# A change to a kernel

A Trainium2 kernel in raw Bass. Each change is traced through the code before it is run; then its result is given, and at the end why.

## The inputs

From the reference program:

~~~python
kernel_name = 'mk_prb_d1_jaxref_r8_934f95'
_drawn_inputs = setup_inputs
def setup_inputs(seed: int=0):
    np.random.seed(seed)
    _w = jnp.asarray
    def _L0_attn_setup():
        import jax, jax.numpy as jnp
        import numpy as np
        D_MODEL, H, DK, DV = (128, 16, 64, 64)
        key = jax.random.key(seed)
        ks = jax.random.split(key, 9)
        s = lambda fan_in: 1.0 / np.sqrt(fan_in)
        return {'x': jax.random.normal(ks[0], (2, 256, D_MODEL), dtype=jnp.float32), 'Wq': jax.random.uniform(ks[1], (D_MODEL, H * DK), jnp.float32, -s(D_MODEL), s(D_MODEL)), 'bq': jax.random.uniform(ks[2], (H * DK,), jnp.float32, -s(D_MODEL), s(D_MODEL)), 'Wk': jax.random.uniform(ks[3], (D_MODEL, DK), jnp.float32, -s(D_MODEL), s(D_MODEL)), 'bk': jax.random.uniform(ks[4], (DK,), jnp.float32, -s(D_MODEL), s(D_MODEL)), 'Wv': jax.random.uniform(ks[5], (D_MODEL, DV), jnp.float32, -s(D_MODEL), s(D_MODEL)), 'bv': jax.random.uniform(ks[6], (DV,), jnp.float32, -s(D_MODEL), s(D_MODEL)), 'Wo': jax.random.uniform(ks[7], (H * DV, D_MODEL), jnp.float32, -s(H * DV), s(H * DV)), 'bo': jax.random.uniform(ks[8], (D_MODEL,), jnp.float32, -s(H * DV), s(H * DV))}
    _L0_attn_in = _L0_attn_setup()
    def _L0_ffn_setup():
        import jax, jax.numpy as jnp
        import numpy as np
        TOP_K = 2
        EPS = 1e-10
        key = jax.random.key(seed)
        k1, k2, k3, k4 = jax.random.split(key, 4)
        B, S, H, E = (4, 256, 128, 8)
        tokens = jax.random.normal(k1, (B, S, H), dtype=jnp.float32)
        router_w = jax.random.normal(k2, (E, H), dtype=jnp.float32) * (1.0 / np.sqrt(H))
        router_b = jax.random.normal(k3, (E,), dtype=jnp.float32) * 0.01
        expert_weights = jax.random.normal(k4, (E, H, H), dtype=jnp.float32) * (1.0 / np.sqrt(H))
        return {'tokens': tokens, 'router_w': router_w, 'router_b': router_b, 'expert_weights': expert_weights}
    _L0_ffn_in = _L0_ffn_setup()
    _d = {'L0_attn_x': _L0_attn_in['x'], 'L0_attn_Wq': _L0_attn_in['Wq'], 'L0_attn_bq': _L0_attn_in['bq'], 'L0_attn_Wk': _L0_attn_in['Wk'], 'L0_attn_bk': _L0_attn_in['bk'], 'L0_attn_Wv': _L0_attn_in['Wv'], 'L0_attn_bv': _L0_attn_in['bv'], 'L0_attn_Wo': _L0_attn_in['Wo'], 'L0_attn_bo': _L0_attn_in['bo'], 'L0_ffn_router_w': _L0_ffn_in['router_w'], 'L0_ffn_router_b': _L0_ffn_in['router_b'], 'L0_ffn_expert_weights': _L0_ffn_in['expert_weights']}
    _x0 = _d['L0_attn_x']
    _d['L0_attn_x'] = jax.random.normal(jax.random.fold_in(jax.random.key(seed), 1), (8, 512, 128), dtype=_x0.dtype)
    del _x0
    return _d
def setup_inputs(seed=0):
    import zlib
    import numpy as np
    out = dict(_drawn_inputs(seed))
    spreads = {}
    factors = {'L0_attn_Wq': 6.265,
     'L0_attn_bq': 8.0,
     'L0_attn_Wk': 6.35,
     'L0_attn_bk': 64.0,
     'L0_attn_Wv': 3.809,
     'L0_attn_bo': 3.744,
     'L0_attn_bv': 2.719}
    for name, (base, spread) in spreads.items():
        noise = np.random.default_rng([zlib.crc32(name.encode()), seed]).standard_normal(out[name].shape)
        drawn = base * np.exp(spread * noise) if base else spread * noise
        out[name] = jnp.asarray(drawn.astype(out[name].dtype))
    for name, factor in factors.items():
        out[name] = (out[name] * factor).astype(out[name].dtype)
    return out
~~~

## The kernel

This version passes the check below. Parts that the changes do not touch are left out, as marked.

~~~python
from contextlib import ExitStack
import concourse.bass as bass
from concourse import mybir
F32 = mybir.dt.float32
F32R = mybir.dt.float32r
F16 = mybir.dt.float16
I32 = mybir.dt.int32
ALU = mybir.AluOpType
ACT = mybir.ActivationFunctionType
AX = mybir.AxisListType
P = 128
B, S, D = 8, 512, 128
H, DK = 16, 64
EXPERTS = 8
T = S // P
PAIRS = H // 2
UNITS = B * H
HALF = EXPERTS // 2
VW = 2 * DK + 1
VS = VW + 1
OW = DK + 1
LN_EPS = 1e-5
MOE_EPS = 1e-10
RSQRT_MAGIC = 0x5F3759DF
NEWTON = 3
EXP_TOP = 8.0
LN_EXP_TOP = 2.0794415416798357
VALUE_TOP = 1024.0
SCALE = float(DK) ** -0.5
LN_STEPS = 3 + 3 * NEWTON
GATE_STEPS = 24
# ... lines 32 to 36 left out
WCOLS = WE0 + EXPERTS * D
BQ0, BK0, BV0, BO0 = 0, PAIRS, PAIRS + 1, PAIRS + 2
RB0 = BO0 + 1
RANK0 = RB0 + EXPERTS
CCOLS = RANK0 + EXPERTS
def live(b, h, ahead):
    return not isinstance(b, int) or 0 <= H * b + h + ahead < UNITS
def build(nc, x, weights, wo, columns, out):
    ctx = ExitStack()
    with ctx:
        def sb(name, shape, dt):
            return ctx.enter_context(nc.sbuf_tensor(name, shape, dt))
        def ps(name, shape, dt=F32):
            return ctx.enter_context(nc.psum_tensor(name, shape, dt))
        def sem(name):
            return ctx.enter_context(nc.semaphore(name))
        w_raw = sb("w_raw", [P, WCOLS], F32)
        w_hi = sb("w_hi", [P, WCOLS], F32R)
        w_lo = sb("w_lo", [P, WCOLS], F32R)
        wo_raw = sb("wo_raw", [P, PAIRS * D], F32)
        wo_hi = sb("wo_hi", [P, PAIRS * D], F32R)
        wo_lo = sb("wo_lo", [P, PAIRS * D], F32R)
        cols = sb("cols", [P, CCOLS], F32)
        ident = sb("ident", [P, P], F32)
# ... lines 61 to 65 left out
        half_bits = sb("half_bits", [P, B * T], I32)
        guess = sb("guess", [P, NEWTON + 1, B * T], I32)
        newton = sb("newton", [P, 2, B * T], F32)
        mean_cur = sb("mean_cur", [P, T], F32)
# ... lines 70 to 140 left out
        def over_batches(eng, body):
            body(0)
            with eng.Fori(1, B - 1) as b:
                body(b)
            body(B - 1)
        block = ctx.enter_context(nc.Block())
        @block.sync
        def _(sp):
# ... lines 149 to 157 left out
            def value(v):
                return v if isinstance(v, int) else sp.snap(v)
            def send_queries(j, p):
                n, m = p % 4, p % 2
                lows = value(j + 1)
                sp.wait_ge(q_lo_set, lows)
                for dst, src in ((q_full_even[0:DK, n, :], q_even[0:DK, n, :]),
                                 (q_full_even[DK:P, n, :], q_lo[0:DK, m, :]),
                                 (q_full_odd[0:DK, n, :], q_lo[DK:P, m, :]),
                                 (q_full_odd[DK:P, n, :], q_even[DK:P, n, :]),
                                 (q_odd[DK:P, n, :], q_even[DK:P, n, :])):
                    sp.dma_start(dst.bitcast(F32), src.bitcast(F32)).then_inc(q_full_in[m], 16)
            def send_shift(u, h):
                n = (h // 2) % 4
                made = value(u + 1)
                sp.wait_ge(shift_row_set, made)
                row = q_even[DK:DK + 1, n, :] if h % 2 == 0 else q_odd[0:1, n, :]
                sp.dma_start(row.bitcast(F32), shift_rows[:, h % 2, :].bitcast(F32)).then_inc(shift_in[h % 2], 16)
            def store(b):
                made, batch, column = value(b + 1), value(b), value(b * (T * D))
                sp.wait_ge(final_set, made)
                sp.dma_start(out[bass.ds(batch, 1)].rearrange("b (t p) d -> p (b t) d", p=P),
                             x_sb[:, bass.ds(column, T * D)].rearrange("p (t d) -> p t d", t=T)).then_inc(stored, 16)
            send_queries(0, 0)
            send_queries(1, 1)
            send_shift(0, 0)
            send_queries(2, 2)
            def body(b):
                for h in range(H):
                    if h == 6 and live(b, h, -H):
                        store(b - 1)
                    if live(b, h, 1):
                        send_shift(b * H + h + 1, h + 1)
                    if h % 2 == 0 and live(b, h, 4) and not (isinstance(b, int) and b == 0 and h == 0):
                        send_queries(b * PAIRS + h // 2 + 2, h // 2 + 2)
            over_batches(sp, body)
            store(B - 1)
            sp.wait_ge(stored, 16 * B)
        @block.gpsimd
        def _(pool):
            def constants(*fills):
                for n, (dst, number) in enumerate(fills):
                    nc.gpsimd.memset(dst, number).then_inc(consts_set, 1)
                    pool.wait_ge(consts_set, n + 1)
            constants((ident[:, :], 0.0), (k_lo_even[DK:P, :].bitcast(F32), 0.0), (k_lo_even[DK:DK + 1, :].bitcast(F32), 1.0),
                      (k_lo_odd[0:DK, :].bitcast(F32), 0.0), (k_lo_odd[0:1, :].bitcast(F32), 1.0),
                      (v_next[:, :], 1.0), (q_odd[0:DK, :, :].bitcast(F32), 0.0))
            nc.gpsimd.affine_select(out=ident[:, :], in_=ident[:, :], compare_op=ALU.not_equal, fill=1.0,
                                    base=0, pattern=[[-1, P]], channel_multiplier=1).then_inc(ident_set, 1)
            def low_exponentials(u, h, tt):
                pool.wait_ge(exp_set, u * T + (tt + 1))
                nc.gpsimd.tensor_tensor(e_lo[:, h % 4, tt, :], e_full[:, tt, :], e_hi[:, h % 4, tt, :],
                                        ALU.subtract).then_inc(e_lo_set, 1)
            def slot(b, h):
                for tt in range(T):
                    if live(b, h, 0):
                        low_exponentials(b * H + h, h, tt)
            def body(b):
                for h in range(H):
                    slot(b, h)
            over_batches(pool, body)
        @block.scalar
        def _(act):
            act.wait_ge(w_in, 16)
            nc.scalar.activation(w_hi[:, 0:WE0], w_raw[:, 0:WE0], ACT.Copy).then_inc(w_hi_set, 1)
            def xt_high(b):
                act.wait_ge(xt_up, b + 1)
                nc.scalar.activation(xt_hi[:, :], side_ps[:, :], ACT.Copy).then_inc(xt_hi_set, 1)
            def k_high(b):
                act.wait_ge(k_up, b + 1)
                nc.scalar.activation(k_hi_next[:, :], side_ps[:, :], ACT.Identity,
                                     bias=cols[:, BK0:BK0 + 1]).then_inc(k_hi_next_set, 1)
            def k_current(b, half):
                if live(b, 0, -H):
                    act.wait_ge(scores_up, b * (H * T) + (2 * half - 2))
                act.wait_ge(k_hi_next_set, b + 1)
                keys = slice(half * (S // 2), (half + 1) * (S // 2))
                nc.scalar.activation(k_hi[:, keys], k_hi_next[:, keys].bitcast(F32), ACT.Copy).then_inc(k_hi_set, 1)
            def v_transposed(b):
                act.wait_ge(v_up, b + 1)
                nc.scalar.activation(v_t[:, :], side_ps[:, :], ACT.Identity,
                                     bias=cols[:, BV0:BV0 + 1]).then_inc(v_t_set, 1)
            def v_high(b):
                act.wait_ge(vt_up, b + 1)
                nc.scalar.activation(v_next[:, :].rearrange("p (t c) -> p t c", t=T)[:, :, DK:2 * DK],
                                     side_ps[:, :].rearrange("p (t c) -> p t c", t=T)[:, :, 0:DK],
                                     ACT.Copy).then_inc(v_hi_set, 1)
            def v_unit_current(b):
                if live(b, 0, -H):
                    act.wait_ge(ot_lo_set, b * PAIRS)
                act.wait_ge(v_scaled_set, b + 1)
                nc.scalar.activation(v_unit[:, :], v_unit_next[:, :], ACT.Copy).then_inc(v_unit_set, 1)
            def exp_logits(b):
                act.wait_ge(shifted_set, b + 1)
                nc.scalar.activation(probs[:, 0, :, :], logits[:, 1, :, :], ACT.Exp).then_inc(exp_logits_set, 1)
            def q_high(j, p):
                act.wait_ge(q_up, j + 1)
                nc.scalar.activation(q_even[:, p % 4, :], work_ps[:, :], ACT.Identity,
                                     bias=cols[:, BQ0 + p % PAIRS:BQ0 + p % PAIRS + 1]).then_inc(q_hi_set, 1)
            def exponentials(u, h, tt):
                act.wait_ge(scores_up, u * T + (tt + 1))
                nc.scalar.activation(e_hi[:, h % 4, tt, :], score_ps[:, tt % 2, :], ACT.Exp,
                                     scale=SCALE)
                if not (isinstance(u, int) and u == 0):
                    act.wait_ge(e_lo_set, u * T + (tt - T + 1))
                nc.scalar.activation(e_full[:, tt, :], score_ps[:, tt % 2, :], ACT.Exp,
                                     scale=SCALE).then_inc(exp_set, 1)
            def out_transposed(j, p, b):
                act.wait_ge(ot_up, j + 1)
                if p == 0:
                    act.wait_ge(v_unit_set, b + 1)
                nc.scalar.activation(ot_hi[:, p % 2, :], work_ps[:, :], ACT.Copy,
                                     scale=v_unit[:, 0:1]).then_inc(ot_hi_set, 1)
            def attention_out(b):
                act.wait_ge(wo_up, b + 1)
                nc.scalar.activation(attn_t[:, :], attn_ps[:, :], ACT.Identity,
                                     bias=cols[:, BO0:BO0 + 1]).then_inc(attn_set, 1)
            act.wait_ge(cols_in, 16)
            xt_high(0)
            q_high(0, 0)
            k_high(0)
            k_current(0, 0)
            k_current(0, 1)
            q_high(1, 1)
            v_transposed(0)
            exp_logits(0)
            act.wait_ge(consts_set, 6)
            v_high(0)
            q_high(2, 2)
            act.wait_ge(experts_in, 16)
            nc.scalar.activation(w_hi[:, WE0:], w_raw[:, WE0:], ACT.Copy).then_inc(w_hi_set, 1)
            def slot(b, h):
                u = b * H + h
                for tt in range(T):
                    if live(b, h, 0):
                        exponentials(u, h, tt)
                    if tt % 2 == 1 and h == 15 and live(b, h, 1):
                        k_current(b + 1, tt // 2)
                    if tt == 0 and h == 4 and live(b, h, 0):
                        v_unit_current(b)
                    if tt == 3 and h == 0 and isinstance(b, int) and b == 0:
                        act.wait_ge(wo_in, 16)
                        nc.scalar.activation(wo_hi[:, :], wo_raw[:, :], ACT.Copy).then_inc(wo_hi_set, 1)
                    if h % 2 == 1 and tt == 3 and live(b, h, 5):
                        p = (h + 1) // 2 + 2
                        q_high(b * PAIRS + p, p)
                    if tt == 2:
                        if h == 10 and live(b, h, H):
                            xt_high(b + 1)
                        if h == 12 and live(b, h, H):
                            k_high(b + 1)
                        if h == 13 and live(b, h, H):
                            v_transposed(b + 1)
                        if h == 14 and live(b, h, H):
                            v_high(b + 1)
                        if h % 2 == 0 and live(b, h, -4):
                            out_transposed(b * PAIRS + (h - 4) // 2, (h - 4) // 2, b)
                    if tt == 3:
                        if h == 3 and live(b, h, -H):
                            attention_out(b - 1)
                        if h == 11 and live(b, h, H):
                            exp_logits(b + 1)
            def body(b):
                for h in range(H):
                    slot(b, h)
            over_batches(act, body)
            for h in range(H, H + 4):
                slot(B - 1, h)
            attention_out(B - 1)
        @block.tensor
        def _(pe):
            work, side = [None], [None]
            def take(bank, next_reader, value):
                if bank[0] is not None:
                    pe.wait_ge(*bank[0])
                bank[0] = (next_reader, value)
            def product(dst, stationary, moving, sem_):
                (s_hi, s_lo), (m_hi, m_lo) = stationary, moving
                nc.tensor.matmul(dst, s_hi, m_hi, start=True, stop=False)
                nc.tensor.matmul(dst, s_hi, m_lo, start=False, stop=False)
                last = nc.tensor.matmul(dst, s_lo, m_hi, start=False, stop=True)
                if sem_ is not None:
                    last.then_inc(sem_, 1)
            def weight(a, n):
                return w_hi[:, a:a + n], w_lo[:, a:a + n]
            def tokens(a, n):
                return xt_hi[:, a:a + n], xt_lo[:, a:a + n]
            def transpose_xn(b):
                take(side, xt_lo_set, b + 1)
                pe.wait_ge(xn_set, b + 1)
                for t in range(T):
                    last = nc.tensor.transpose(side_ps[:, t * P:(t + 1) * P], xn[:, t, :], ident[:, :])
                last.then_inc(xt_up, 1)
            def project_k(b):
                take(side, k_lo_next_set, b + 1)
                pe.wait_ge(xt_hi_set, b + 1)
                pe.wait_ge(xt_lo_set, b + 1)
                product(side_ps[:, :], weight(KK0, 2 * DK), tokens(0, S), k_up)
            def project_v(b):
                take(side, v_t_set, b + 1)
                product(side_ps[:, :], weight(VV0, 2 * DK), tokens(0, S), v_up)
            def transpose_v(b):
                take(side, v_next_set, b + 1)
                pe.wait_ge(v_scaled_set, b + 1)
                for t in range(T):
                    last = nc.tensor.transpose(side_ps[:, t * P:(t + 1) * P], v_scaled[:, t * P:(t + 1) * P],
                                               ident[:, :])
                last.then_inc(vt_up, 1)
            def route(b):
                take(side, logits_set, b + 1)
                pe.wait_ge(xt_hi_set, b + 1)
                pe.wait_ge(xt_lo_set, b + 1)
                for t in range(T):
                    product(side_ps[:, t * EXPERTS:(t + 1) * EXPERTS], tokens(t * P, P), weight(RT0, EXPERTS),
                            router_up if t == T - 1 else None)
            def project_q(j, p, b_next):
                take(work, q_lo_set, j + 1)
                if p == PAIRS:
                    pe.wait_ge(xt_hi_set, b_next + 1)
                    pe.wait_ge(xt_lo_set, b_next + 1)
                elif isinstance(j, int) and j == 0:
                    pe.wait_ge(xt_hi_set, 1)
                    pe.wait_ge(xt_lo_set, 1)
                product(work_ps[:, :], weight(WQ0 + (p % PAIRS) * P, P), tokens(0, S), q_up)
            def experts(b, item):
                t, half = item // 2, item % 2
                if isinstance(b, int) and b == 0 and item == 0:
                    pe.wait_ge(w_hi_set, 2)
                    pe.wait_ge(w_lo_set, 2)
                take(side, experts_step, (b * (2 * T) + (item + 1)) * HALF)
                product(side_ps[:, :], tokens(t * P, P), weight(WE0 + half * S, S), experts_up)
            def maxima(u, h, st):
                j2 = (h // 2) % 2
                if st == 0:
                    pe.wait_ge(q_full_in[j2], q_full_value(u, h))
                if not (isinstance(u, int) and u * T + st < 2):
                    pe.wait_ge(max_set, u * T + (st - 1))
                q = q_full_even if h % 2 == 0 else q_full_odd
                k = k_hi_next if h % H < 4 else k_hi
                nc.tensor.matmul(max_ps[:, st % 2, :], q[:, (h // 2) % 4, st * P:(st + 1) * P], k[:, :],
                                 start=True, stop=True).then_inc(max_up, 1)
            def q_full_value(u, h):
                return (u - h % 4) * 20 + 80
            def shift_row(u, h):
                take(side, shift_row_set, u + 1)
                pe.wait_ge(max_set, u * T + T)
                nc.tensor.transpose(side_ps[0:T, 0:P], neg_max[:, h % 4, :], ident[:, :]).then_inc(shift_up, 1)
            def scores(u, h, tt):
                if tt == 0:
                    pe.wait_ge(shift_in[h % 2], (u - h % 2) * 8 + 16)
                if not (isinstance(u, int) and u * T + tt < 2):
                    pe.wait_ge(exp_set, u * T + (tt - 1))
                n, keys = (h // 2) % 4, slice(tt * P, (tt + 1) * P)
                full, high, low = ((q_full_even, q_even, k_lo_even) if h % 2 == 0 else (q_full_odd, q_odd, k_lo_odd))
                nc.tensor.matmul(score_ps[:, tt % 2, :], k_hi[:, keys], full[:, n, :], start=True, stop=False)
                nc.tensor.matmul(score_ps[:, tt % 2, :], low[:, keys], high[:, n, :],
                                 start=False, stop=True).then_inc(scores_up, 1)
            def weighted_values(u, h, st):
                if st == 0:
                    pe.wait_ge(e_lo_set, u * T + T)
                    if not (isinstance(u, int) and u == 0):
                        pe.wait_ge(o_pair_set, u)
                queries = slice(st * P, (st + 1) * P)
                for tt in range(T):
                    v_lo = v_cur[:, tt * VS:tt * VS + DK]
                    v_hi = v_cur[:, tt * VS + DK:tt * VS + VW]
                    high, low = e_hi[:, h % 4, tt, queries], e_lo[:, h % 4, tt, queries]
                    nc.tensor.matmul(pv_ps[:, st, :], high, v_hi, start=(tt == 0), stop=False)
                    nc.tensor.matmul(pv_ps[:, st, 0:DK], high, v_lo, start=False, stop=False)
                    last = nc.tensor.matmul(pv_ps[:, st, :], low, v_hi, start=False, stop=(tt == T - 1))
                if st == T - 1:
                    last.then_inc(pv_up, 1)
            def transpose_out(j, p):
                take(work, ot_lo_set, j + 1)
                pe.wait_ge(o_pair_set, j * 2 + 2)
                for t in range(T):
                    last = nc.tensor.transpose(work_ps[:, t * P:(t + 1) * P], o_pair[:, p % 2, t, :], ident[:, :])
                last.then_inc(ot_up, 1)
            def project_out(b, j, p):
                if p == 0:
                    if live(b, 0, -H):
                        pe.wait_ge(attn_set, b)
                    else:
                        pe.wait_ge(wo_lo_set, 1)
                pe.wait_ge(ot_lo_set, j + 1)
                w, n = slice(p * D, (p + 1) * D), p % 2
                nc.tensor.matmul(attn_ps[:, :], wo_hi[:, w], ot_hi[:, n, :], start=(p == 0), stop=False)
                nc.tensor.matmul(attn_ps[:, :], wo_hi[:, w], ot_lo[:, n, :], start=False, stop=False)
                last = nc.tensor.matmul(attn_ps[:, :], wo_lo[:, w], ot_hi[:, n, :],
                                        start=False, stop=(p == PAIRS - 1))
                if p == PAIRS - 1:
                    last.then_inc(wo_up, 1)
            def transpose_final(b):
                take(work, final_set, b + 1)
                pe.wait_ge(attn_set, b + 1)
                for t in range(T):
                    last = nc.tensor.transpose(work_ps[:, t * P:(t + 1) * P], attn_t[:, t * P:(t + 1) * P],
                                               ident[:, :])
                last.then_inc(final_up, 1)
# ... lines 457 to 459 left out
            pe.wait_ge(w_lo_set, 1)
            project_q(0, 0, 0)
            project_k(0)
            project_q(1, 1, 0)
            project_v(0)
            route(0)
            transpose_v(0)
            project_q(2, 2, 0)
            pe.wait_ge(k_hi_next_set, 1)
            for st in range(T):
                maxima(0, 0, st)
            shift_row(0, 0)
            for st in range(T):
                maxima(1, 1, st)
            def slot(b, h):
                u = b * H + h
                if h == 2 and live(b, h, 0):
                    pe.wait_ge(v_cur_set, b + 1)
                if h == 14 and live(b, h, 2):
                    pe.wait_ge(k_hi_next_set, b + 2)
                for tt in range(T):
                    if h == 0 and tt % 2 == 0:
                        pe.wait_ge(k_hi_set, b * 2 + (tt // 2 + 1))
                        pe.wait_ge(k_lo_set, b * 2 + (tt // 2 + 1))
                    if live(b, h, 0):
                        scores(u, h, tt)
                    if tt == 1 and live(b, h, 1):
                        shift_row(u + 1, h + 1)
                    if live(b, h, -2):
                        for st in ((), (0, 1), (), (2, 3))[tt]:
                            weighted_values(u - 2, h - 2, st)
                    if live(b, h, 2):
                        maxima(u + 2, h + 2, tt)
                    if tt == 1 and h == 5 and live(b, h, -H):
                        transpose_final(b - 1)
                    if tt == 2:
                        if 2 <= h < 2 + EXPERTS and live(b, h, 0):
                            experts(b, h - 2)
                        if h == 10 and live(b, h, H):
                            transpose_xn(b + 1)
                        if h == 11 and live(b, h, H):
                            route(b + 1)
                        if h == 12 and live(b, h, H):
                            project_k(b + 1)
                        if h == 13 and live(b, h, H):
                            project_v(b + 1)
                        if h == 14 and live(b, h, H):
                            transpose_v(b + 1)
                        if h % 2 == 0 and live(b, h, -4):
                            transpose_out(b * PAIRS + (h - 4) // 2, (h - 4) // 2)
                    if tt == 2 and h % 2 == 1 and live(b, h, -5):
                        p = (h - 5) // 2
                        project_out(b if p >= 0 else b - 1, b * PAIRS + p, p % PAIRS)
                    if h % 2 == 1 and tt == 3 and live(b, h, 5):
                        p = (h + 1) // 2 + 2
                        project_q(b * PAIRS + p, p, b + 1)
            def body(b):
                if isinstance(b, int) and b == 0:
                    work[0], side[0] = (q_lo_set, 3), (shift_row_set, 1)
                else:
                    work[0], side[0] = (q_lo_set, b * PAIRS + 3), (shift_row_set, b * H + 1)
                for h in range(H):
                    slot(b, h)
            over_batches(pe, body)
            for h in range(H, H + 4):
                slot(B - 1, h)
            transpose_final(B - 1)
        @block.vector
        def _(dve):
            gate = [0, 0]
            def step(ins):
                gate[1] += 1
                ins.then_inc(gate_step, 1)
                dve.wait_ge(gate_step, gate[0] * GATE_STEPS + gate[1])
            def begin(b, done):
                gate[:] = b, done
            def wide(a):
                return a.rearrange("p (t o) -> p t o", o=1).broadcast_to([P, T, EXPERTS])
            def ln_statistics(tiles):
                for t in tiles:
                    last = nc.vector.bn_stats(stats[:, t, :], x_sb[:, t * D:(t + 1) * D])
                last.then_inc(stats_set, 1)
            def ln_moments(n, tiles):
                dve.wait_ge(stats_set, n + 1)
                for t in tiles:
                    last = nc.vector.bn_aggr(moments[:, t, :], stats[:, t, :])
                last.then_inc(moments_set, 1)
            def ln_guess(n, tiles, groups):
                first = n * LN_STEPS
                dve.wait_ge(moments_set, groups)
                a = slice(tiles[0], tiles[-1] + 1)
                nc.vector.tensor_copy(mean[:, a], moments[:, a, 0])
                nc.vector.tensor_scalar(var_eps[:, a], moments[:, a, 1], LN_EPS, None, ALU.add).then_inc(ln_step, 1)
                dve.wait_ge(ln_step, first + 1)
                nc.vector.tensor_scalar(half_bits[:, a], var_eps[:, a].bitcast(I32), 1, None,
                                        ALU.arith_shift_right).then_inc(ln_step, 1)
                dve.wait_ge(ln_step, first + 2)
                nc.vector.tensor_scalar(guess[:, 0, a], half_bits[:, a], -1.0, float(RSQRT_MAGIC), ALU.mult,
                                        ALU.add).then_inc(ln_step, 1)
            def ln_newton(n, tiles, i):
                first = n * LN_STEPS + 3 * i + 3
                dve.wait_ge(ln_step, first)
                a = slice(tiles[0], tiles[-1] + 1)
                y, y_next = guess[:, i, a].bitcast(F32), guess[:, i + 1, a].bitcast(F32)
                nc.vector.tensor_tensor(newton[:, 0, a], y, y, ALU.mult).then_inc(ln_step, 1)
                dve.wait_ge(ln_step, first + 1)
                nc.vector.scalar_tensor_tensor(out=newton[:, 1, a], in0=newton[:, 0, a], scalar=-0.5,
                                               in1=var_eps[:, a], op0=ALU.mult, op1=ALU.mult).then_inc(ln_step, 1)
                dve.wait_ge(ln_step, first + 2)
                nc.vector.scalar_tensor_tensor(out=y_next, in0=newton[:, 1, a], scalar=1.5, in1=y,
                                               op0=ALU.add, op1=ALU.mult).then_inc(ln_step, 1)
            def ln_to_come(h, tt):
                every = range(T, B * T)
                if tt == 3 and h < B - 1:
                    if h == 0:
                        dve.wait_ge(x_rest_in, 16 * (B - 1))
                    ln_statistics(range((h + 1) * T, (h + 2) * T))
                if tt == 2 and 1 <= h < B:
                    ln_moments(h, range(h * T, (h + 1) * T))
                if tt == 3 and h == B - 1:
                    ln_guess(1, every, B)
                if (h, tt) in ((B, 0), (B, 1), (B, 2)):
                    ln_newton(1, every, tt)
            def normalise(b, tiles):
                if tiles[0] == 0:
                    if isinstance(b, int) and b < 2:
                        dve.wait_ge(ln_step, (b + 1) * LN_STEPS)
                    if isinstance(b, int):
                        tokens = slice(b * T, (b + 1) * T)
                    else:
                        tokens = bass.ds(b * T, T)
                    nc.vector.tensor_copy(mean_cur[:, :], mean[:, tokens])
                    nc.vector.tensor_copy(inv_cur[:, :],
                                          guess[:, NEWTON, tokens].bitcast(F32)).then_inc(ln_cur_set, 1)
                    dve.wait_ge(ln_cur_set, b + 1)
                for t in tiles:
                    last = nc.vector.tensor_scalar(xn[:, t, :], x_sb[:, bass.ds((b * T + t) * D, D)],
                                                   mean_cur[:, t:t + 1], inv_cur[:, t:t + 1], ALU.subtract, ALU.mult)
                if t == T - 1:
                    last.then_inc(xn_set, 1)
            def low_weights(n, a, z):
                dve.wait_ge(w_hi_set, n)
                nc.vector.tensor_tensor(w_lo[:, a:z], w_raw[:, a:z], w_hi[:, a:z].bitcast(F32),
                                        ALU.subtract).then_inc(w_lo_set, 1)
            def xt_low(b):
                dve.wait_ge(xt_hi_set, b + 1)
                nc.vector.tensor_tensor(xt_lo[:, :], side_ps[:, :], xt_hi[:, :].bitcast(F32),
                                        ALU.subtract).then_inc(xt_lo_set, 1)
            def k_low(b):
                dve.wait_ge(k_hi_next_set, b + 1)
                nc.vector.scalar_tensor_tensor(out=k_lo_next[:, :], in0=side_ps[:, :], scalar=cols[:, BK0:BK0 + 1],
                                               in1=k_hi_next[:, :].bitcast(F32), op0=ALU.add,
                                               op1=ALU.subtract).then_inc(k_lo_next_set, 1)
            def k_current(b, half):
                if live(b, 0, -H):
                    dve.wait_ge(scores_up, b * (H * T) + (2 * half - 2))
                dve.wait_ge(k_lo_next_set, b + 1)
                keys = slice(half * (S // 2), (half + 1) * (S // 2))
                nc.vector.tensor_copy(k_lo_even[0:DK, keys], k_lo_next[0:DK, keys].bitcast(F32))
                nc.vector.tensor_copy(k_lo_odd[DK:P, keys], k_lo_next[DK:P, keys].bitcast(F32)).then_inc(k_lo_set, 1)
# ... lines 620 to 631 left out
            def v_low(b):
                dve.wait_ge(v_hi_set, b + 1)
                nxt = v_next[:, :].rearrange("p (t c) -> p t c", t=T)
                nc.vector.tensor_tensor(nxt[:, :, 0:DK],
                                        side_ps[:, :].rearrange("p (t c) -> p t c", t=T)[:, :, 0:DK],
                                        nxt[:, :, DK:2 * DK], ALU.subtract).then_inc(v_next_set, 1)
# ... lines 638 to 641 left out
            def shift_logits(b):
                dve.wait_ge(router_up, b + 1)
                bias = cols[:, RB0:RB0 + EXPERTS].rearrange("p (o e) -> p o e", o=1).broadcast_to([P, T, EXPERTS])
                nc.vector.tensor_tensor(logits[:, 0, :, :],
                                        side_ps[:, 0:T * EXPERTS].rearrange("p (t e) -> p t e", t=T),
                                        bias, ALU.add).then_inc(logits_set, 1)
                dve.wait_ge(logits_set, b + 1)
                gate[:] = b, 0
                step(nc.vector.tensor_reduce(small[:, 0, :], logits[:, 0, :, :], AX.X, ALU.max))
                nc.vector.tensor_tensor(logits[:, 1, :, :], logits[:, 0, :, :], wide(small[:, 0, :]),
                                        ALU.subtract).then_inc(shifted_set, 1)
            def row(i):
                return small[:, i, :]
# ... lines 655 to 679 left out
            def gates_chosen(b):
                begin(b, 13)
                choose(1, probs[:, 2, :, :], row(5))
# ... lines 683 to 695 left out
            def gates_spread(b):
# ... lines 697 to 703 left out
                assert gate[1] == GATE_STEPS, gate
            def experts(b, item, few):
                t, half = item // 2, item % 2
                if few[0] == 0:
                    dve.wait_ge(experts_up, b * (2 * T) + (item + 1))
                acc = x_sb[:, bass.ds((b * T + t) * D, D)]
                for e in few:
                    done = (b * (2 * T) + item) * HALF + e
                    if not (isinstance(done, int) and done == 0):
                        dve.wait_ge(experts_step, done)
                    nc.vector.scalar_tensor_tensor(
                        out=acc, in0=side_ps[:, e * D:(e + 1) * D],
                        scalar=gates[:, t, half * HALF + e:half * HALF + e + 1],
                        in1=acc, op0=ALU.mult, op1=ALU.add).then_inc(experts_step, 1)
            def q_low(j, p):
                dve.wait_ge(q_hi_set, j + 1)
                nc.vector.scalar_tensor_tensor(out=q_lo[:, p % 2, :], in0=work_ps[:, :],
                                               scalar=cols[:, BQ0 + p % PAIRS:BQ0 + p % PAIRS + 1],
                                               in1=q_even[:, p % 4, :].bitcast(F32), op0=ALU.add,
                                               op1=ALU.subtract).then_inc(q_lo_set, 1)
            def maxima(u, h, st):
                dve.wait_ge(max_up, u * T + (st + 1))
                nc.vector.tensor_reduce(neg_max[:, h % 4, st:st + 1], max_ps[:, st % 2, :], AX.X, ALU.max,
                                        negate=True).then_inc(max_set, 1)
            def shift_row(u, h):
                dve.wait_ge(shift_up, u + 1)
                nc.vector.tensor_scalar(shift_rows[:, h % 2, :], side_ps[0:T, 0:P], LN_EXP_TOP / SCALE, None,
                                        ALU.add).then_inc(shift_row_set, 1)
# ... lines 732 to 735 left out
            def normalise_out(u, h):
                dve.wait_ge(recip_set, u + 1)
                head = slice((h % 2) * DK, (h % 2) * DK + DK)
                r = recip[:, h % 2, :].rearrange("p (t o) -> p t o", o=1).broadcast_to([P, T, DK])
                nc.vector.tensor_tensor(o_pair[:, (h // 2) % 2, :, head], pv_ps[:, :, 0:DK], r,
                                        ALU.mult).then_inc(o_pair_set, 1)
            def ot_low(j, p):
                dve.wait_ge(ot_hi_set, j + 1)
                nc.vector.scalar_tensor_tensor(out=ot_lo[:, p % 2, :], in0=work_ps[:, :], scalar=v_unit[:, 0:1],
                                               in1=ot_hi[:, p % 2, :].bitcast(F32), op0=ALU.mult,
                                               op1=ALU.subtract).then_inc(ot_lo_set, 1)
            def final(b):
                dve.wait_ge(final_up, b + 1)
                acc = x_sb[:, bass.ds(b * (T * D), T * D)]
                nc.vector.tensor_tensor(acc, work_ps[:, :], acc, ALU.add).then_inc(final_set, 1)
            dve.wait_ge(x_in, 16)
            ln_statistics(range(T))
            ln_moments(0, range(T))
            ln_guess(0, range(T), 1)
            for i in range(NEWTON):
                ln_newton(0, range(T), i)
            normalise(0, range(T))
            low_weights(1, 0, WE0)
            dve.wait_ge(cols_in, 16)
# ... lines 760 to 763 left out
            dve.wait_ge(rank_set, 1)
            xt_low(0)
            q_low(0, 0)
            k_low(0)
            k_current(0, 0)
            k_current(0, 1)
            q_low(1, 1)
            scale_v(0)
            shift_logits(0)
            v_low(0)
            gates_softmax(0)
            gates_first(0)
            for st in range(T):
                maxima(0, 0, st)
            shift_row(0, 0)
            q_low(2, 2)
            for st in range(T):
                maxima(1, 1, st)
            low_weights(2, WE0, WCOLS)
            gates_second(0)
            gates_chosen(0)
            gate_pieces = (gates_softmax, gates_first, gates_second, gates_chosen, gates_weights, gates_factor,
                           gates_spread)
            pieces_at = {(12, 3): 0, (13, 3): 1, (14, 3): 2, (15, 3): 3, (0, 2): 4, (0, 3): 5, (1, 2): 6}
            def slot(b, h):
                u = b * H + h
                if h == 2 and live(b, h, 0):
                    v_current(b)
                item = h - 2
                if live(b, h, -3):
                    invert_denominators(u - 3, h - 3)
                if 0 < item <= 2 * T and live(b, h, 0):
                    experts(b, item - 1, (3,))
                if live(b, h, -3):
                    normalise_out(u - 3, h - 3)
                for tt in range(T):
                    if tt == 1:
                        if live(b, h, 1):
                            shift_row(u + 1, h + 1)
                        if h % 2 == 0 and live(b, h, 4) and not (isinstance(b, int) and b == 0 and h == 0):
                            q_low(b * PAIRS + h // 2 + 2, h // 2 + 2)
                        if h % 2 == 1 and live(b, h, -5):
                            ot_low(b * PAIRS + (h - 5) // 2, (h - 5) // 2)
                    if tt == 3:
                        if 0 <= item < 2 * T and live(b, h, 0):
                            experts(b, item, (2,))
                        if h == 10 and live(b, h, H):
                            xt_low(b + 1)
                        if h == 12 and live(b, h, H):
                            k_low(b + 1)
                        if h == 14 and live(b, h, H):
                            v_low(b + 1)
                        if h == 8 and live(b, h, H):
                            normalise(b + 1, range(0, T // 2))
                        if h == 9 and live(b, h, H):
                            normalise(b + 1, range(T // 2, T))
                        if h == 15 and live(b, h, 1):
                            k_current(b + 1, 0)
                    if isinstance(b, int) and b == 0:
                        ln_to_come(h, tt)
                        if (h, tt) == (2, 1):
                            dve.wait_ge(wo_hi_set, 1)
                            nc.vector.tensor_tensor(wo_lo[:, :], wo_raw[:, :], wo_hi[:, :].bitcast(F32),
                                                    ALU.subtract).then_inc(wo_lo_set, 1)
                    if (h, tt) in pieces_at and live(b, h, H if h >= 12 else 0):
                        gate_pieces[pieces_at[h, tt]](b + 1 if h >= 12 else b)
                    if live(b, h, 2):
                        maxima(u + 2, h + 2, tt)
                    if tt == 1 and h == 5 and live(b, h, -H):
                        final(b - 1)
                    if tt == 0 and h == 14 and live(b, h, H):
                        scale_v(b + 1)
                    if tt == 2:
                        if 0 <= item < 2 * T and live(b, h, 0):
                            experts(b, item, (0, 1))
                        if h == 11 and live(b, h, H):
                            shift_logits(b + 1)
                    if tt == 3 and h == 15 and live(b, h, 1):
                        k_current(b + 1, 1)
            def body(b):
                for h in range(H):
                    slot(b, h)
            over_batches(dve, body)
            for h in range(H, H + 4):
                slot(B - 1, h)
            final(B - 1)
_OUT = (B, S, D)
def kernel(**inputs):
    import numpy as np
    import concourse.bacc as bacc
    from concourse.bass_utils import run_bass_kernel_spmd
    g = {k.removeprefix("L0_attn_").removeprefix("L0_ffn_"): np.asarray(v) for k, v in inputs.items()}
    weights = np.concatenate([g["Wk"], g["Wk"], g["Wv"], g["Wv"], g["router_w"].T, g["Wq"],
                              g["expert_weights"].transpose(1, 0, 2).reshape(D, EXPERTS * D)], axis=1)
    wo = g["Wo"].reshape(PAIRS, P, D).transpose(1, 0, 2).reshape(P, PAIRS * D)
    columns = np.concatenate([
        g["bq"].reshape(PAIRS, P).T, np.tile(g["bk"], 2)[:, None], np.tile(g["bv"], 2)[:, None], g["bo"][:, None],
# ... lines 861 to 865 left out
    args = [nc.dram_tensor(f"in_{n}", a.shape, F32, kind="ExternalInput").ap() for n, a in arrays.items()]
    args.append(nc.dram_tensor("out_0", _OUT, F32, kind="ExternalOutput").ap())
# ... lines 868 to 871 left out
~~~

## The check

Each version is built for the chip and then run in the instruction-level simulator with its race detector on. The run must end, and the outputs must be finite and agree with the reference within bounds. A version can fail by a data race, a semaphore race, a deadlock, NaN or inf, wrong values, a read of memory that it has not written, or a refusal by the build. The simulator fills memory that was never written with NaN and refuses most reads of bytes that still belong to an earlier tile.

## Change 1, to the kernel above

~~~diff
--- before.py
+++ after.py
@@ -184,12 +184,13 @@
             send_queries(2, 2)
             def body(b):
                 for h in range(H):
-                    if h == 6 and live(b, h, -H):
+                    if h == 7 and live(b, h, -H):
                         store(b - 1)
                     if live(b, h, 1):
                         send_shift(b * H + h + 1, h + 1)
-                    if h % 2 == 0 and live(b, h, 4) and not (isinstance(b, int) and b == 0 and h == 0):
-                        send_queries(b * PAIRS + h // 2 + 2, h // 2 + 2)
+                    if h % 2 == 1 and live(b, h, 5):
+                        p = (h + 1) // 2 + 2
+                        send_queries(b * PAIRS + p, p)
             over_batches(sp, body)
             store(B - 1)
             sp.wait_ge(stored, 16 * B)
@@ -298,30 +299,30 @@
                     if tt == 3 and h == 0 and isinstance(b, int) and b == 0:
                         act.wait_ge(wo_in, 16)
                         nc.scalar.activation(wo_hi[:, :], wo_raw[:, :], ACT.Copy).then_inc(wo_hi_set, 1)
-                    if h % 2 == 1 and tt == 3 and live(b, h, 5):
+                    if h % 2 == 1 and tt == 0 and live(b, h, 5):
                         p = (h + 1) // 2 + 2
                         q_high(b * PAIRS + p, p)
                     if tt == 2:
-                        if h == 10 and live(b, h, H):
+                        if h == 9 and live(b, h, H):
                             xt_high(b + 1)
+                        if h == 11 and live(b, h, H):
+                            k_high(b + 1)
                         if h == 12 and live(b, h, H):
-                            k_high(b + 1)
+                            v_transposed(b + 1)
                         if h == 13 and live(b, h, H):
-                            v_transposed(b + 1)
-                        if h == 14 and live(b, h, H):
                             v_high(b + 1)
                         if h % 2 == 0 and live(b, h, -4):
                             out_transposed(b * PAIRS + (h - 4) // 2, (h - 4) // 2, b)
                     if tt == 3:
-                        if h == 3 and live(b, h, -H):
+                        if h == 4 and live(b, h, -H):
                             attention_out(b - 1)
-                        if h == 11 and live(b, h, H):
+                        if h == 10 and live(b, h, H):
                             exp_logits(b + 1)
             def body(b):
                 for h in range(H):
                     slot(b, h)
             over_batches(act, body)
-            for h in range(H, H + 4):
+            for h in range(H, H + 5):
                 slot(B - 1, h)
             attention_out(B - 1)
         @block.tensor
@@ -490,29 +491,30 @@
                             weighted_values(u - 2, h - 2, st)
                     if live(b, h, 2):
                         maxima(u + 2, h + 2, tt)
-                    if tt == 1 and h == 5 and live(b, h, -H):
-                        transpose_final(b - 1)
                     if tt == 2:
                         if 2 <= h < 2 + EXPERTS and live(b, h, 0):
                             experts(b, h - 2)
+                        if h == 9 and live(b, h, H):
+                            transpose_xn(b + 1)
                         if h == 10 and live(b, h, H):
-                            transpose_xn(b + 1)
+                            route(b + 1)
                         if h == 11 and live(b, h, H):
-                            route(b + 1)
+                            project_k(b + 1)
                         if h == 12 and live(b, h, H):
-                            project_k(b + 1)
+                            project_v(b + 1)
                         if h == 13 and live(b, h, H):
-                            project_v(b + 1)
-                        if h == 14 and live(b, h, H):
                             transpose_v(b + 1)
                         if h % 2 == 0 and live(b, h, -4):
                             transpose_out(b * PAIRS + (h - 4) // 2, (h - 4) // 2)
-                    if tt == 2 and h % 2 == 1 and live(b, h, -5):
-                        p = (h - 5) // 2
-                        project_out(b if p >= 0 else b - 1, b * PAIRS + p, p % PAIRS)
-                    if h % 2 == 1 and tt == 3 and live(b, h, 5):
-                        p = (h + 1) // 2 + 2
-                        project_q(b * PAIRS + p, p, b + 1)
+                    if tt == 0:
+                        if h % 2 == 0 and live(b, h, -6):
+                            p = (h - 6) // 2
+                            project_out(b if p >= 0 else b - 1, b * PAIRS + p, p % PAIRS)
+                        if h == 6 and live(b, h, -H):
+                            transpose_final(b - 1)
+                        if h % 2 == 1 and live(b, h, 5):
+                            p = (h + 1) // 2 + 2
+                            project_q(b * PAIRS + p, p, b + 1)
             def body(b):
                 if isinstance(b, int) and b == 0:
                     work[0], side[0] = (q_lo_set, 3), (shift_row_set, 1)
@@ -521,7 +523,7 @@
                 for h in range(H):
                     slot(b, h)
             over_batches(pe, body)
-            for h in range(H, H + 4):
+            for h in range(H, H + 5):
                 slot(B - 1, h)
             transpose_final(B - 1)
         @block.vector
@@ -570,15 +572,17 @@
                                                op0=ALU.add, op1=ALU.mult).then_inc(ln_step, 1)
             def ln_to_come(h, tt):
                 every = range(T, B * T)
-                if tt == 3 and h < B - 1:
-                    if h == 0:
+                n = 2 * h + (tt + 1) // 2
+                if tt % 2 == 1 and n < B:
+                    if n == 1:
                         dve.wait_ge(x_rest_in, 16 * (B - 1))
-                    ln_statistics(range((h + 1) * T, (h + 2) * T))
-                if tt == 2 and 1 <= h < B:
-                    ln_moments(h, range(h * T, (h + 1) * T))
-                if tt == 3 and h == B - 1:
+                    ln_statistics(range(n * T, (n + 1) * T))
+                n = 2 * h + tt // 2 - 1
+                if tt % 2 == 0 and 1 <= n < B:
+                    ln_moments(n, range(n * T, (n + 1) * T))
+                if (h, tt) == (5, 3):
                     ln_guess(1, every, B)
-                if (h, tt) in ((B, 0), (B, 1), (B, 2)):
+                if h == 6 and tt < NEWTON:
                     ln_newton(1, every, tt)
             def normalise(b, tiles):
                 if tiles[0] == 0:
@@ -784,7 +788,7 @@
             gates_chosen(0)
             gate_pieces = (gates_softmax, gates_first, gates_second, gates_chosen, gates_weights, gates_factor,
                            gates_spread)
-            pieces_at = {(12, 3): 0, (13, 3): 1, (14, 3): 2, (15, 3): 3, (0, 2): 4, (0, 3): 5, (1, 2): 6}
+            pieces_at = {(11, 1): 0, (12, 1): 1, (14, 1): 2, (15, 1): 3, (0, 1): 4, (1, 1): 5, (1, 3): 6}
             def slot(b, h):
                 u = b * H + h
                 if h == 2 and live(b, h, 0):
@@ -797,25 +801,25 @@
                 if live(b, h, -3):
                     normalise_out(u - 3, h - 3)
                 for tt in range(T):
-                    if tt == 1:
-                        if live(b, h, 1):
-                            shift_row(u + 1, h + 1)
-                        if h % 2 == 0 and live(b, h, 4) and not (isinstance(b, int) and b == 0 and h == 0):
-                            q_low(b * PAIRS + h // 2 + 2, h // 2 + 2)
-                        if h % 2 == 1 and live(b, h, -5):
-                            ot_low(b * PAIRS + (h - 5) // 2, (h - 5) // 2)
+                    if tt == 1 and live(b, h, 1):
+                        shift_row(u + 1, h + 1)
+                    if tt == 2 and h % 2 == 1 and live(b, h, 5):
+                        p = (h + 1) // 2 + 2
+                        q_low(b * PAIRS + p, p)
                     if tt == 3:
                         if 0 <= item < 2 * T and live(b, h, 0):
                             experts(b, item, (2,))
-                        if h == 10 and live(b, h, H):
+                        if h % 2 == 0 and live(b, h, -4):
+                            ot_low(b * PAIRS + (h - 4) // 2, (h - 4) // 2)
+                        if h == 9 and live(b, h, H):
                             xt_low(b + 1)
-                        if h == 12 and live(b, h, H):
+                        if h == 11 and live(b, h, H):
                             k_low(b + 1)
-                        if h == 14 and live(b, h, H):
+                        if h == 13 and live(b, h, H):
                             v_low(b + 1)
+                        if h == 7 and live(b, h, H):
+                            normalise(b + 1, range(0, T // 2))
                         if h == 8 and live(b, h, H):
-                            normalise(b + 1, range(0, T // 2))
-                        if h == 9 and live(b, h, H):
                             normalise(b + 1, range(T // 2, T))
                         if h == 15 and live(b, h, 1):
                             k_current(b + 1, 0)
@@ -825,18 +829,18 @@
                             dve.wait_ge(wo_hi_set, 1)
                             nc.vector.tensor_tensor(wo_lo[:, :], wo_raw[:, :], wo_hi[:, :].bitcast(F32),
                                                     ALU.subtract).then_inc(wo_lo_set, 1)
-                    if (h, tt) in pieces_at and live(b, h, H if h >= 12 else 0):
-                        gate_pieces[pieces_at[h, tt]](b + 1 if h >= 12 else b)
+                    if (h, tt) in pieces_at and live(b, h, H if h > 1 else 0):
+                        gate_pieces[pieces_at[h, tt]](b + 1 if h > 1 else b)
                     if live(b, h, 2):
                         maxima(u + 2, h + 2, tt)
-                    if tt == 1 and h == 5 and live(b, h, -H):
+                    if tt == 0 and h == 6 and live(b, h, -H):
                         final(b - 1)
-                    if tt == 0 and h == 14 and live(b, h, H):
+                    if tt == 0 and h == 13 and live(b, h, H):
                         scale_v(b + 1)
                     if tt == 2:
                         if 0 <= item < 2 * T and live(b, h, 0):
                             experts(b, item, (0, 1))
-                        if h == 11 and live(b, h, H):
+                        if h == 10 and live(b, h, H):
                             shift_logits(b + 1)
                     if tt == 3 and h == 15 and live(b, h, 1):
                         k_current(b + 1, 1)
~~~

### Trace

1. Hunks, in order.
- SP: `store(b - 1)` moves from h 6 to 7. `send_queries` moves from even h to odd h, with p = (h+1)//2+2. It touches q_full_*, q_odd, q_full_in[m] and q_lo_set.
- ACT: `q_high` moves from tt 3 to tt 0 of odd h. `xt_high`, `k_high`, `v_transposed` and `v_high` go to h 9, 11, 12, 13. `attention_out` goes to h 4 and `exp_logits` to h 10. The tail gains slot 20.
- PE: `transpose_xn`, `route`, `project_k`, `project_v` and `transpose_v` go to h 9 to 13, all on side_ps. `project_out` goes to even h, tt 0, p = (h-6)//2. `transpose_final` goes to h 6, and `project_q` to tt 0. The tail gains slot 20.
- DVE: the `ln_to_come` schedule, `pieces_at`, `q_low` (odd h, tt 2), `ot_low` (even h, tt 3), `xt_low`, `k_low`, `v_low` (h 9, 11, 13, tt 3), `normalise` (h 7, 8), `final` (h 6, tt 0), `scale_v` (h 13) and `shift_logits` (h 10).

2. Query indices. Does every pair still get projected once? The prologue does j = 0, 1, 2. Batch 0, h = 1 gives p = 3, j = 3; h = 15 gives p = 10, j = 10. Batch 1, h = 1 gives j = 11. Batch 7 is live while 112+h+5 < 128, so the last is h = 9, p = 7, j = 63. PE, ACT, DVE and SP use the same formula, so the 64 pairs agree.

3. Is q_full_in[m] incremented for pair j before PE has waited for pair j-2? For j = 3, slot 1, PE runs `maxima(3, 3, 0)`, whose `pe.wait_ge(q_full_in[j2], q_full_value(u, h))` asks for (3-3)*20+80 = 80. The `if tt == 0:` block with `project_q(3, 3, ...)` stands after it. `send_queries(3, 3)` needs q_lo_set 4, which follows q_up 4, which follows that wait. The same wait covers overwriting q_lo[:, 1], because the DMA reads of pair 1 have landed. For q_even[:, 3] nothing earlier exists; for j = 10, slot 15, pair 6 was last scored in slot 13. The order holds.

4. work_ps order: project_q at odd h tt 0, transpose_out at even h tt 2, transpose_final at slot 6 tt 0. Batch entry sets `(q_lo_set, b * PAIRS + 3)`. The last use in slot 15 is j = (b-1)*8+10, whose reader value is b*8+3, equal. Slot 5 project_q waits for ot_lo_set of slot 4, which DVE raises in slot 4 tt 3, before anything that depends on slot 5. No cycle here.

5. project_out and its tail. In slot 4, p = -1, j = b*8-1, p%8 = 7, so wo_up reaches b there; ACT `attention_out(b - 1)` at slot 4 tt 3 gives attn_set b. Slot 6 tt 0 `project_out` p = 0 waits for attn_set b, and `transpose_final` waits for the same value. In the tail, slots 16, 18, 20 give p = 5, 6, 7; slot 20 has 112+20-6 = 126 < 128, live. DVE's last ot_low is in slot 18, inside its four tail slots. These counts close.

6. Layer-norm schedule, b = 0. Statistics n = 1, 2 in slot 0 (tt 1, 3), then up to n = 7 at slot 3 tt 1. Moments n = 1 at slot 1 tt 0, n = 7 at slot 4 tt 0. moments_set is 8 by then, and `ln_guess(1, every, B)` at (5, 3) waits for 8. Newton steps run in slot 6, tt 0 to 2. `normalise(1, ...)` at slot 7 tt 3 waits for 2*LN_STEPS, all issued before it.

7. side_ps in slot 9. PE, tt 2, b = 0, first meets `if 2 <= h < 2 + EXPERTS and live(b, h, 0): experts(b, h - 2)`, with 2+8 = 10, so h = 9 runs item 7. Its take sets side[0] = (experts_step, (0*8+8)*4) = (experts_step, 32). The next lines are new: `if h == 9 and live(b, h, H): transpose_xn(b + 1)`, live since 9+16 < 128. Its `take(side, xt_lo_set, b + 1)` therefore waits for experts_step >= 32.

8. Who raises experts_step to 32? Each item gives four increments, e = 0 to 3. Items 0 to 6 give 28. Item 7: DVE slot 9 tt 2 `experts(b, item, (0, 1))` gives 29 and 30; slot 9 tt 3 `experts(b, item, (2,))` gives 31. The fourth is `if 0 < item <= 2 * T ...: experts(b, item - 1, (3,))` at the start of slot 10 (item = 8). So 32 comes only from DVE slot 10.

9. Can DVE reach slot 10? In slot 9 tt 3, after `experts(b, item, (2,))`, the new `if h == 9 and live(b, h, H): xt_low(b + 1)` runs `dve.wait_ge(xt_hi_set, 2)`. xt_hi_set is 1 from `xt_high(0)`. The second increment is ACT's `xt_high(1)` at slot 9 tt 2, behind `act.wait_ge(xt_up, 2)`. xt_up 2 is the `then_inc(xt_up, 1)` at the end of `transpose_xn(1)`, behind the wait for 32. The cycle is: PE waits for DVE's slot 10 instruction, DVE waits for ACT, ACT waits for PE. Before the change, transpose_xn and xt_low were both in slot 10, and the (3,) call at its start preceded xt_low.

10. Could another path break it? experts_step has only the increment in DVE's `experts`, and DVE waits in its own program order. The Trainium skill (PSUM page) calls the VectorE queue strict FIFO, and each engine has its own stream, so slot 10 cannot overtake. The xn_set wait does not matter: normalise ended in slot 8, and the side wait stands before it.

11. Remaining places, briefly. In slot 10, route's reader and shift_logits at DVE tt 2 come after the (3,) call, so that placement has no such cycle. v_unit at slot 4 tt 0 waits for ot_lo_set b*8, given in slot 2 tt 3. The bodies of choose, gates_factor, gates_first, gates_second, gates_softmax, gates_spread, gates_weights, invert_denominators, kernel, scale_v and v_current are partly left out and are not judged.

12. Weighing. The slot 9 cycle is met in the first batch and holds on every schedule, with experts_step at 31 against 32. No race was found in the slots before it. The forecast is that the run stops with PE, ACT and DVE waiting on each other, and SP and Pool starved behind them.

Verdict before the run: it deadlocks (chance of passing: 2 in 100).

### Result

The version deadlocked.

~~~text
DeadlockException: Deadlock detected!
simulate(): machine quiescent with 41 timeline(s) still parked — deadlock:
  core 0 I-1186: parked on SemWait { wait: SyncWait { sync_type: semaphore, id: 116, ant_name: Some("xt_up"), wait_mode: sem_ge_imm, wait_value: Some(2), wait_reg: None }, receive_overhead_ns: 8 }
  core 0 I-135: parked on SemWait { wait: SyncWait { sync_type: semaphore, id: 149, ant_name: Some("shift_row_set"), wait_mode: sem_ge_imm, wait_value: Some(12), wait_reg: None }, receive_overhead_ns: 0 }
  core 0 I-3025: parked on SemWait { wait: SyncWait { sync_type: semaphore, id: 140, ant_name: Some("experts_step"), wait_mode: sem_ge_imm, wait_value: Some(32), wait_reg: None }, receive_overhead_ns: 12 }
[cut]
~~~

## Trying a fix

Steps 7 to 9 found this fault. I-3025's experts_step 32 is PE's take in transpose_xn(1); I-1186's xt_up 2 is ACT's xt_high(1); shift_row_set 12 is likely SP's send_shift(11, 11). The list is cut. Item 7 needs its fourth increment before DVE's xt_low(1).

~~~diff
--- before.py
+++ after.py
@@ -797,5 +797,5 @@
                 if live(b, h, -3):
                     invert_denominators(u - 3, h - 3)
-                if 0 < item <= 2 * T and live(b, h, 0):
+                if 0 < item < 2 * T and live(b, h, 0):
                     experts(b, item - 1, (3,))
                 if live(b, h, -3):
@@ -809,5 +809,5 @@
                     if tt == 3:
                         if 0 <= item < 2 * T and live(b, h, 0):
-                            experts(b, item, (2,))
+                            experts(b, item, (2, 3) if item == 2 * T - 1 else (2,))
                         if h % 2 == 0 and live(b, h, -4):
                             ot_low(b * PAIRS + (h - 4) // 2, (h - 4) // 2)
~~~

In slot 9, DVE now raises experts_step to 32 before xt_low(1), so transpose_xn(1), xt_high(1) and xt_low(1) can proceed. Items 0 to 6 still finish in the next slot, and each batch still gives 32 increments. The moved side_ps, work_ps and gate stages recount without another cycle, and xt_hi is replaced after item 7's matmuls. The remaining risk lies in left-out bodies such as scale_v and gates_softmax, or a race the stop hid. Chance of passing: 88 in 100.

The patched version passed the check.

The pass confirms that the cycle is gone and that it hid no second fault that this check finds, in the moved gate stages too; the patched version was not run on a chip. The patch cures the fault and keeps every move of the change. It gives up only the deferral of item 7's `e = 3` to slot 10; items 0 to 6 keep theirs. The printed lines show no second place to mend.

## Why change 1 failed

The deciding rule comes from the code: an engine's later instruction cannot satisfy a wait that its own earlier wait depends on. Before the change `xt_low` stood in slot 10, after the `(3,)` call at that slot's start, so DVE issued item 7's last reader of the bank before it waited for work that depends on the transposes. A chip would hang too (not run): the Trainium skill's page on debugging hangs names unsatisfiable semaphore waits as a cause.

The trace in hindsight. The forecast was right. Steps 7 to 9 decided it, and they hold. Step 12's starved SP agrees with the message; for Pool the printed part shows nothing.

Since the failing run stopped in batch 0, it settled nothing about the later-batch and tail counts of steps 4 and 5, nor about the later-batch runs of the left-out bodies that step 11 sets aside. The patched version ran through all batches and the tail with the change's other moves in place, and its pass supports those counts in the simulator.

To carry over. When work that reuses a buffer, such as a shared PSUM bank, moves earlier, count the previous reader's increments up to that point in the reader engine's own order, and check that the last one that the moved work needs precedes any wait on that engine which depends on the moved work.
